# A change to a kernel

A Trainium2 kernel in raw Bass for eight cores. Each change is traced through the code before it is run; then its result is given, and at the end why.

## The inputs

From the reference program:

~~~python
kernel_name = 'mk_recurrent_d2_jaxref_r8_80c78b'
~~~

The reference program's inputs, by name, type and shape, before any split over the cores:

~~~text
L0_attn_x: float32 [1, 1024, 256]
L0_attn_Wq: float32 [256, 256]
L0_attn_bq: float32 [256]
L0_attn_Wk: float32 [256, 256]
L0_attn_bk: float32 [256]
L0_attn_Wv: float32 [256, 256]
L0_attn_bv: float32 [256]
L0_attn_Wo: float32 [256, 256]
L0_attn_bo: float32 [256]
L0_ffn_wq_gate: int32 [704, 256]
L0_ffn_s_gate: float32 [704]
L0_ffn_wq_up: int32 [704, 256]
L0_ffn_s_up: float32 [704]
L0_ffn_wq_down: int32 [256, 704]
L0_ffn_s_down: float32 [256]
L1_attn_Wq: float32 [256, 2048]
L1_attn_Wk: float32 [256, 512]
L1_attn_Wv: float32 [256, 512]
L1_attn_Wo: float32 [2048, 256]
L1_ffn_Wr: float32 [8, 256]
L1_ffn_Wg: float32 [8, 176, 256]
L1_ffn_Wu: float32 [8, 176, 256]
L1_ffn_Wd: float32 [8, 256, 176]
L1_ffn_Wsg: float32 [352, 256]
L1_ffn_Wsu: float32 [352, 256]
L1_ffn_Wsd: float32 [256, 352]
~~~

## The kernel

This version passes the check below. Parts that the changes do not touch are left out, as marked.

~~~python
from contextlib import ExitStack
from itertools import zip_longest
import numpy as np
import concourse.bass as bass
from concourse import mybir
F32, F32R = mybir.dt.float32, mybir.dt.float32r
F16, BF16, I32 = mybir.dt.float16, mybir.dt.bfloat16, mybir.dt.int32
ALU = mybir.AluOpType
ACT = mybir.ActivationFunctionType
AX = mybir.AxisListType
CORES = 8
P = 128
T = 1024
D = 256
NT = T // P
NK = D // P
HALF = 512
NC = T // HALF
EPS = 1e-5
MASKED = -3.0e38
H0, DH0 = 16, 16
SCALE0 = DH0 ** -0.5
# ... lines 23 to 31 left out
ROWS = T // CORES
ROWS_T = ROWS // NT
# ... lines 34 to 42 left out
    def sb(self, name, shape, dt):
        return self.stack.enter_context(self.nc.sbuf_tensor(self.tag + name, shape, dt))
    def ps(self, name, shape, dt=F32):
        return self.stack.enter_context(self.nc.psum_tensor(self.tag + name, shape, dt))
    def sem(self, name):
        return self.stack.enter_context(self.nc.semaphore(self.tag + name))
def f32(ap):
    return ap.bitcast(F32)
def three_pass(pe, out, terms, start=True, stop=True, check=True):
    n, last = 0, None
# ... lines 53 to 58 left out
def attention0(nc, w, x0, xn_tok, xn_hi, xn_lo, ident, zero, qz, kz, vz, wv, diag_ident, diag_mask, diag_mask_t, att):
    TH = NT // NC
    PAIR = 2
    EXTRA = 2 * DH0
    half = lambda c: slice(c * HALF, c * HALF + HALF)
# ... lines 64 to 71 stand in the diff
    MAX_UNITS = (
        (((3, 0, 512),), ((0, 0, 128), (2, 0, 384)), ((1, 0, 256),)),
# ... lines 74 to 81 left out
    NP = len(PHASES)
    COUNT = [HG * len(EXP_UNITS[c]) for _, c in PHASES]
    FIRST = [sum(COUNT[:p]) for p in range(NP)]
    ALL = sum(COUNT)
    units = [(p, u, hh) for p, (_, c) in enumerate(PHASES) for u in range(len(EXP_UNITS[c])) for hh in range(HG)]
    quads = [(p, u) for p, (_, c) in enumerate(PHASES) for u in range(len(EXP_UNITS[c]))]
    LAST_QUAD = [(FIRST[p] + COUNT[p]) // HG - 1 for p in range(NP)]
# ... lines 89 to 98 stand in the diff
    STEPS = T_STEP[-1] + 1
    width = lambda unit: sum(w for _, _, w in unit)
    ring_jobs = list(BEFORE)
    for step in range(STEPS):
        ring_jobs += [("S", step)] if step < ALL else []
# ... lines 104 to 147 stand in the diff
        m_ready, m_done = s.sem("a0_m_ready"), s.sem("a0_m_done")
        m_placed = [s.sem(f"a0_m_placed{n}") for n in range(2)]
# ... lines 150 to 152 left out
        def bank_of(job):
            return ring[ring_index[job] % NB]
# ... lines 155 to 158 left out
        def in_order(x):
            return x.rearrange("p (h a b) -> p h b a", a=2, b=2)
# ... lines 161 to 202 stand in the diff
                    for side in range(2):
                        row = 64 * side + EXTRA
# ... lines 205 to 218 stand in the diff
                for sem, group in w["loads"]:
                    sp.wait_ge(sem, 16 * len(group))
            @block.tensor
            def _(pe):
                def bank_free(job):
# ... lines 224 to 242 stand in the diff
                    last.then_inc(tab_ready, 1)
                def norm_transposed(b):
                    bank = bank_free(("X", b))
                    for t in range(PAIR * b, PAIR * b + PAIR):
                        pe.wait_ge(norm_done[t // TH], t % TH + 1)
# ... lines 248 to 251 left out
                def project(j):
                    kind, g, c = PROJ[j // 2]
                    bank = bank_free(("J", j))
                    if j % 8 == 0:
                        pe.wait_ge(w_lo_done[g], 3 * NK)
                    if j in (0, 4):
                        pe.wait_ge(lo_done, TH // PAIR * (c + 1))
# ... lines 259 to 264 stand in the diff
                        pe.wait_ge(wv_lo_done, 2)
                        pe.wait_ge(v_hi_done, 3)
                    out = bank[:, 0:D]
                    three_pass(pe, out, [(xn_hi[:, k, tok(t)], xn_lo[:, k, tok(t)], wv["wv_hi"][:, k, :], wv["wv_lo"][:, k, :])
                                         for k in range(NK)], stop=False)
                    pe.matmul(out, wv["ident_r"][:, :], wv["bv_hi"][:, :], start=False, stop=False)
                    pe.matmul(out, wv["ident_r"][:, :], wv["bv_lo"][:, :], start=False, stop=True).then_inc(v_ready, 1)
                def pieces(n):
                    p, u, hh = units[n]
                    pair, rows = where(p, hh)
# ... lines 275 to 284 stand in the diff
                        last = pe.matmul(bank[:, at:at + w_], qz[rows, i // QBLOCKS, pair, i % QBLOCKS * P:i % QBLOCKS * P + P], kz[rows, pair, k:k + w_],
                                         start=True, stop=not diag)
                        at += w_
                        if diag:
                            yield
# ... lines 290 to 297 left out
                def scores(n):
                    p, u, hh = units[n]
                    pair, rows = where(p, hh)
                    if n == FIRST[p]:
                        pe.wait_ge(m_placed[p % 2], 16 * 2 * (p // 2 + 1))
                    bank, at = bank_free(("R", n)), 0
# ... lines 304 to 318 left out
                def weighted(quad):
# ... lines 320 to 322 left out
                    if quad == 0:
                        pe.wait_ge(v_out, NT)
                        pe.wait_ge(vz_set, 1)
# ... lines 326 to 335 left out
                def maxima_transposed(p):
                    pe.wait_ge(neg_lo_done, 2 * p + 2)
                    bank = bank_free(("m", p))
                    pe.transpose(bank[0:2 * HG * QBLOCKS, 0:P], f32(neg_parts[:, p % 2, :, :, :]).rearrange("p s n r -> p (s n r)"), ident[:, :]).then_inc(m_ready, 1)
                def heads_transposed(p):
                    pe.wait_ge(o_done, p + 1)
                    bank = bank_free(("T", p))
                    for b in range(QBLOCKS):
                        last = pe.transpose(bank[:, b * P:b * P + P], o_sb[:, p % 2, b * P:b * P + P], ident[:, :])
# ... lines 345 to 351 stand in the diff
                    for p in range(NP):
                        if M_STEP[p] == step:
                            maxima_transposed(p)
# ... lines 355 to 360 stand in the diff
                    if step >= LAG_PV and (step - LAG_PV) % HG == 0 and (step - LAG_PV) // HG < len(quads):
                        weighted((step - LAG_PV) // HG)
                    for p in range(NP):
                        if T_STEP[p] == step:
# ... lines 365 to 440 stand in the diff
                    n = step - LAG
                    if 0 <= n < ALL:
                        p, u, hh = units[n]
                        w_ = width(EXP_UNITS[PHASES[p][1]][u])
                        if n == 0:
                            act.wait_ge(r_lo_done, NU)
# ... lines 447 to 458 left out
                    for p in range(NP):
                        if pv_step(LAST_QUAD[p]) + 1 == step:
                            act.wait_ge(pv_done, LAST_QUAD[p] + 1)
                            if p >= 2:
                                act.wait_ge(t_ready, p - 1)
# ... lines 464 to 498 stand in the diff
                    pool.wait_ge(neg_done, p + 1)
                    if p >= 2:
                        pool.wait_ge(m_ready, p - 1)
                    for n in range(2):
                        pool.tensor_copy(hi[n], side[n]).then_inc(neg_hi_done, 1)
# ... lines 504 to 524 stand in the diff
                    pool.tensor_copy(to, src).then_inc(masks_done, 1)
                for p in range(2, NP):
                    negated(p)
            @block.vector
            def _(dve):
                def norm_stats(c):
                    for t in range(TH * c, TH * c + TH):
                        dve.wait_ge(*w["x_loaded"][t])
                        dve.bn_stats(stats[:, t, :], x0[:, t, :]).then_inc(stats_done, 1)
                    for t in range(TH * c, TH * c + TH):
                        dve.wait_ge(stats_done, t + 1)
# ... lines 536 to 548 stand in the diff
                            step = dve.tensor_tensor(y2, y, y, ALU.mult)
                        elif n == 3:
                            step = dve.tensor_tensor(z, y2, ve, ALU.mult)
                        elif n == 4:
                            step = dve.tensor_scalar(y2, z, -0.5, 1.5, ALU.mult, ALU.add)
                        else:
                            step = dve.tensor_tensor(rstd, y, y2, ALU.mult)
                    step.then_inc(small_done, 1)
# ... lines 557 to 563 stand in the diff
                    dve.wait_ge(hi_done, b + 1)
                    dve.tensor_tensor(xn_lo[:, :, cut], bank_of(("X", b))[:, :].rearrange("p (k c) -> p k c", k=NK),
                                      f32(xn_hi[:, :, cut]), ALU.subtract).then_inc(lo_done, 1)
                def rope(j):
# ... lines 568 to 573 stand in the diff
                        dve.wait_ge(r_lo_done, u - 1)
                    q = 2 * kind + g
                    dve.scalar_tensor_tensor(terms[:, u % 2, swapped, :], bank_of(("J", j))[:, :], bias[:, swapped, q:q + 1],
                                             tab[:, swapped, half(c)], ALU.add, ALU.mult).then_inc(terms_done, 1)
                    if u < 2 and swapped:
# ... lines 579 to 619 stand in the diff
                        p, u, hh = units[step]
# ... lines 621 to 623 left out
                        dve.tensor_reduce(part[:, c, g % 2, by_side(hh), slot:slot + w_ // P],
                                          bank_of(("S", step))[:, 0:w_].rearrange("p (b x) -> p b x", x=P), AX.X,
                                          ALU.max).then_inc(max_done, 1)
                    for j in J_STEP:
                        if J_STEP[j] + 2 == step:
                            rope(j)
                    for p, (g, c) in enumerate(PHASES):
                        end = FIRST[p] + COUNT[p]
                        if step == end - 1:
# ... lines 633 to 638 left out
                        if T_STEP[p] == step:
# ... lines 640 to 643 left out
                            dve.reciprocal(rinv[:, p % 2, :, :], sums[:, :, :, DH0]).then_inc(rinv_done, 1)
# ... lines 645 to 649 left out
def out0_project1(nc, att, w0, w1, s_down, sc, x0, s_tok, xn_hi, xn_lo, x_tok, xn_tok, ident, small, kT, v, qT, gate):
    UNITS = NC * FT0
    TH = NT // NC
    TB = HALF // D
    RU = 4
    half = lambda c: slice(c * HALF, c * HALF + HALF)
# ... lines 656 to 659 left out
    KVW = KV1 * DH1
# ... lines 661 to 664 left out
    with Scope(nc) as s:
# ... lines 666 to 669 left out
        raw, w_lo = w0["raw"], w0["lo"]
        a_hi, a_lo, wo_hi, wo_lo = w0["a_hi"], w0["a_lo"], w0["wo_hi"], w0["wo_lo"]
        t1, t2, rot = (s.sb(f"b1_{n}", [P, 2, KVW], F32) for n in ("t1", "t2", "rot"))
# ... lines 673 to 679 left out
        mv = s.sb("m_mv", [P, NT, 2], F32)
        ln, power = s.sb("m_ln", [P, 5, NT], F32), s.sb("m_power", [P, 1], F32)
# ... lines 682 to 685 left out
        bank = [s.ps(f"m_bank{b}", [P, HALF]) for b in range(8)]
        aT = bank[4:8]
        A, B = bank[4:6], bank[6:8]
# ... lines 689 to 695 left out
        w_hi_done, w_lo_done = s.sem("f0_w_hi_done"), s.sem("f0_w_lo_done")
# ... lines 697 to 700 left out
        stats_done, aggr_done, small_done = s.sem("ln_stats_done"), s.sem("ln_aggr_done"), s.sem("ln_small_done")
        norm_done, power_set = s.sem("ln_norm_done"), s.sem("ln_power_set")
# ... lines 703 to 709 left out
        q_ready, terms_done, rot_done = s.sem("b1_q_ready"), s.sem("b1_terms_done"), s.sem("b1_rot_done")
        tp_ready, tp_done = s.sem("b1_tp_ready"), s.sem("b1_tp_done")
        def wait_down(engine, n):
            if n % FT0 == FT0 - 1:
                engine.wait_ge(tile_ready, TH * (n // FT0 + 1))
            else:
                engine.wait_ge(down_done, n + 1 - n // FT0)
        with nc.Block() as block:
            @block.sync
            def _(sp):
                w1["load"](sp)
                sp.wait_ge(y_ready, NT // TB)
                w1["load_last"](sp)
            @block.tensor
            def _(pe):
# ... lines 725 to 729 left out
                def attention_out(b):
                    pe.wait_ge(a_lo_done, NK * (b * TB // TH + 1))
# ... lines 732 to 735 left out
                def gate_up0(n):
                    c, t = n // FT0, n % FT0
                    if n == 0:
                        pe.wait_ge(a_lo_done, NC * NK)
                    if c == 0:
                        pe.wait_ge(w_hi_done, t + 1)
                        pe.wait_ge(w_lo_done, t + 1)
# ... lines 743 to 749 left out
                def down0(n):
                    c, t = n // FT0, n % FT0
                    pe.wait_ge(h_lo_done, n + 1)
                    if t == 0:
                        pe.wait_ge(y_done, TH // TB * (c + 1))
# ... lines 755 to 762 left out
                def norm_transposed(t):
                    pe.wait_ge(norm_done, t + 1)
# ... lines 765 to 775 left out
                def key_value(t):
# ... lines 777 to 779 left out
                    if t >= 2:
                        pe.wait_ge(terms_done, 3 * (t - 1))
# ... lines 782 to 787 left out
                def to_tp(kind, n):
# ... lines 789 to 801 left out
                    else:
                        r = n if kind == "K" else NT + n
                        pe.wait_ge(rot_done, r + 1)
# ... lines 805 to 878 left out
            def _(act):
# ... lines 880 to 897 left out
                def norm_hi(t):
                    act.wait_ge(xT_ready, t + 1)
                    act.activation(xn_hi[:, :, tok(t)], N[t % 2][:, 0:D].rearrange("p (k c) -> p k c", k=NK), ACT.Copy)\
                       .then_inc(hi_done, 1)
                def own_columns(odd):
                    act.wait_ge(lo_done, NT - 1 + odd)
                    tiles = lambda x: x.rearrange("p k (a b i) -> p k a b i", b=2, i=ROWS_T)[:, :, :, odd, :]
# ... lines 905 to 908 left out
                def values(t):
# ... lines 910 to 971 left out
            def _(pool):
# ... lines 973 to 978 left out
                def rotate(r):
                    pool.wait_ge(terms_done, 3 * r + 3)
                    if r >= 2:
                        job = ("K", r - 2) if r - 2 < NT else ("Q", r - 2 - NT)
                        pool.wait_ge(tp_ready, tp_index[job] + 1)
                    pool.tensor_tensor(rot[:, r % 2, :], t1[:, r % 2, :], t2[:, r % 2, :], ALU.add).then_inc(rot_done, 1)
                def root(c):
                    cut = slice(TH * c, TH * c + TH)
                    pool.wait_ge(small_done, 6 * c + 1)
                    if c == 0:
                        pool.wait_ge(power_set, 1)
                    pool.tensor_tensor(ln[:, 1, cut], ln[:, 0, cut], power[:, :].broadcast_to([P, TH]), ALU.pow).then_inc(small_done, 1)
# ... lines 991 to 1058 left out
                def norm_lo(t):
                    dve.wait_ge(hi_done, t + 1)
                    dve.tensor_tensor(xn_lo[:, :, tok(t)], N[t % 2][:, 0:D].rearrange("p (k c) -> p k c", k=NK),
                                      f32(xn_hi[:, :, tok(t)]), ALU.subtract).then_inc(lo_done, 1)
                def rope(r, x, table, n):
                    if r >= 2 and n == 0:
                        dve.wait_ge(rot_done, r - 1)
                    cos, sin = table[:, 0:HH], table[:, HH:3 * HH]
                    wide = lambda tab, n: tab.unsqueeze(1).broadcast_to([P, n, HH])
                    heads = x[:, 0:KVW].rearrange("p (h d) -> p h d", h=KV1)
                    swapped = t2[:, r % 2, :].rearrange("p (h d) -> p h d", h=KV1)
                    if n == 0:
                        term = dve.tensor_tensor(t1[:, r % 2, :].rearrange("p (h d) -> p h d", h=2 * KV1),
                                                 x[:, 0:KVW].rearrange("p (h d) -> p h d", h=2 * KV1),
                                                 wide(cos, 2 * KV1), ALU.mult)
                    elif n == 1:
                        term = dve.tensor_tensor(swapped[:, :, 0:HH], heads[:, :, HH:DH1], wide(sin[:, 0:HH], KV1), ALU.mult)
                    else:
                        term = dve.tensor_tensor(swapped[:, :, HH:DH1], heads[:, :, 0:HH], wide(sin[:, HH:DH1], KV1),
                                                 ALU.mult)
                    term.then_inc(terms_done, 1)
# ... lines 1080 to 1174 left out
def attention1(nc, x_tok, sel, kT, v, qT, gate, ident, ident_bf, mask, wo_dram, out):
# ... lines 1176 to 1184 left out
    RP = 4
# ... lines 1186 to 1188 left out
        wo = s.sb("a1_wo", [P, KV1 * GH1, D], F32)
        prob = s.sb("a1_prob", [P, RP, T], F32)
# ... lines 1191 to 1199 left out
        X = [s.ps(f"a1_X{b}", [P, HALF]) for b in range(2)]
# ... lines 1201 to 1205 left out
        rinv_done, norm_done, x_ready = s.sem("a1_rinv_done"), s.sem("a1_norm_done"), s.sem("a1_x_ready")
# ... lines 1207 to 1337 left out
        ident = s.sb("ident", [P, P], F32)
# ... lines 1339 to 1342 left out
        small = {"wr": s.sb("wr", [P, NK, E1], F32), "earlier": s.sb("earlier", [P, E1 * E1], F32),
                 "pick": s.sb("pick", [P, CORES], F32)}
        mask1 = s.sb("mask1", [P, T // QB], BF16)
        zero = s.sb("zero", [P, 1], F32)
        first = s.sb("first", [P, 2 * NT * D], F32)
        att = first[:, 0:NT * D].rearrange("p (t d) -> p t d", t=NT)
        x0 = first[:, NT * D:2 * NT * D].rearrange("p (t d) -> p t d", t=NT)
        v1 = first[:, :].rearrange("p (t d) -> p t d", t=NT)
        second = s.sb("second", [P, NT * D], F32)
        xn_tok = second[:, :].rearrange("p (t d) -> p t d", t=NT)
        xn_hi = s.sb("xn_hi", [P, NK, T], F32R)
        xn_lo = s.sb("xn_lo", [P, NK, T], F32R)
        wo_hi = s.sb("wo_hi", [P, NK, D], F32R)
# ... lines 1356 to 1360 left out
            qz = s0.sb("qz", [P, NC, H0 // 2, HALF], F32R)
            kz = s0.sb("kz", [P, H0 // 2, T], F32R)
            vz = s0.sb("vz", [P, NT, H0, 2 * DH0], F32)
            wv = {"wv_hi": s0.sb("wv_hi", [P, NK, D], F32R), "wv_lo": s0.sb("wv_lo", [P, NK, D], F32R),
                  "bv_hi": s0.sb("bv_hi", [P, D], F32R), "bv_lo": s0.sb("bv_lo", [P, D], F32R),
                  "ident_r": s0.sb("ident_r", [P, P], F32R)}
            raw = first[:, 0:NT * D].rearrange("p (k c) -> p k c", k=NK)
            w = {"w0": raw[:, :, 0:2 * D], "wv": raw[:, :, 2 * D:3 * D], "wo": raw[:, :, 3 * D:4 * D], "wo_hi": wo_hi, "wo_lo": wo_lo,
                 "w0_hi": s0.sb("w0_hi", [P, NK, 2, 2, 2, P], F32R), "w0_lo": s0.sb("w0_lo", [P, NK, 2, 2, 2, P], F32R),
                 "bias_rows": s0.sb("bias_rows", [4, P], F32), "bv": s0.sb("bv", [P, D], F32),
                 "mask1": s0.sb("mask1_f32", [P, T // QB], F32), "diag": s0.sb("diag_f32", [P, 3, 2, P], F32),
                 "rope_c": s0.sb("rope0_c", [P, NT, 2, DH0], F32), "rope_s": s0.sb("rope0_s", [P, NT, 2, DH0], F32)}
# ... lines 1373 to 1381 left out
            weights = [[(tiles(w["w0"])[:, k, :, g, :], tiles(a["w0"][:, :, 0:2 * D])[:, k, :, g, :]) for k in range(NK)] for g in range(2)]
# ... lines 1383 to 1470 left out
    for name, tab in (("rope0_c", c0), ("rope0_s", s0)):
# ... lines 1472 to 1481 left out
        rows = core + CORES * np.arange(ROWS)
# ... lines 1483 to 1505 left out
    x0 = x["L0_attn_x"].reshape(T, D)
# ... lines 1507 to 1532 left out
~~~

## The check

Each version is built for the chip and then run in the instruction-level simulator with its race detector on. The run must end, and the outputs must be finite and agree with the reference within bounds. A version can fail by a data race, a semaphore race, a deadlock, NaN or inf, wrong values, a read of memory that it has not written, or a refusal by the build. The simulator fills memory that was never written with NaN and refuses most reads of bytes that still belong to an earlier tile.

## Change 1, to the kernel above

~~~diff
--- before.py
+++ after.py
@@ -64,8 +64,10 @@
     tok = lambda t: slice(t * P, t * P + P)
     PROJ = tuple((kind, g, c) for g in range(2) for c in range(NC) for kind in (1, 0))
     NU = len(PROJ)
-    SIDE_PAIRS = H0 // 4
+    TP = H0 // 4
     PLACES = (((0, 0), (DH0, 0), (3 * DH0, 1)), ((0, 0), (DH0, 1), (3 * DH0, 0)))
+    DVE_COPIES = [(u, n) for u in range(2) for n in (1, 3)]
+    ACT_COPIES = [(u, n) for u in range(2) for n in (0, 2)] + [(u, n) for u in range(2, NU) for n in range(TP)]
     PHASES = ((0, 0), (1, 0), (0, 1), (1, 1), (2, 0), (2, 1), (3, 1), (3, 0))
     HG = 4
     QBLOCKS = HALF // P
@@ -89,10 +91,13 @@
     LAG = 39
     LAG_PV = LAG + 6
     NB, RING = 7, 3
-    BEFORE = [("B", n) for n in range(2 * NC + 1)] + [("X", 0), ("X", 1), ("J", 0), ("J", 1), ("X", 2), ("X", 3)] + \
-             [("J", j) for j in range(2, 8)] + [("V", t) for t in range(TH)]
-    J_STEP = {8: 2, 9: 4, 10: 8, 11: 10, 12: 15, 13: 17, 14: 22, 15: 24}
-    V_STEP = {4: 6, 5: 13, 6: 20, 7: 29}
+    TABLES = {0: (0, 0), 1: (0, 1), 3: (1, 0), 4: (1, 1)}
+    Z = lambda u: [("Z", TP * u + n) for n in range(TP)]
+    BEFORE = [("B", 0), ("B", 1), ("X", 0), ("X", 1), ("B", 2)] + [("J", j) for j in range(4)] + Z(0) + \
+             [("B", 3), ("B", 4), ("X", 2), ("X", 3)] + Z(1)
+    J_STEP = {2 * u + n: 5 * u - 9 + n for u in range(2, NU) for n in range(2)}
+    Z_STEP = {u: J_STEP[2 * u + 1] + 9 for u in range(2, NU)}
+    V_STEP = {t: 5 * t + 3 for t in range(NT)}
     pv_step = lambda quad: HG * quad + LAG_PV
     M_STEP = [FIRST[p] + COUNT[p] + 3 for p in range(NP)]
     T_STEP = [pv_step(LAST_QUAD[p]) + 3 for p in range(NP)]
@@ -104,44 +109,45 @@
         ring_jobs += [("R", step - LAG)] if 0 <= step - LAG < ALL else []
         ring_jobs += [("m", p) for p in range(NP) if M_STEP[p] == step]
         ring_jobs += [("J", j) for j in J_STEP if J_STEP[j] == step]
+        ring_jobs += [job for u in Z_STEP if Z_STEP[u] == step for job in Z(u)]
         ring_jobs += [("V", t) for t in V_STEP if V_STEP[t] == step]
         ring_jobs += [("T", p) for p in range(NP) if T_STEP[p] == step]
     ring_index = {job: r for r, job in enumerate(ring_jobs)}
     with Scope(nc) as s:
         stats = s.sb("n0_stats", [P, NT, 6], F32)
         mv = s.sb("n0_mv", [P, NT, 2], F32)
-        ln = s.sb("n0_ln", [P, 6, NT], F32)
-        warm = s.sb("n0_warm", [P, 2], F32)
+        ln = s.sb("n0_ln", [P, 5, NT], F32)
+        warm, power, one = s.sb("n0_warm", [P, 1], F32), s.sb("n0_power", [P, 1], F32), s.sb("r0_one", [P, 1], F32)
         tab = s.sb("r0_tab", [P, 2, T], F32)
         split = s.sb("r0_split", [P, 2, 2, HALF], F32R)
         bias = s.sb("r0_bias", [P, 2, 2 * NC], F32)
         prob = s.sb("a0_prob", [P, RING, HG, HALF], F32)
         terms = prob[:, 0:2, 0:2, :]
         rot = terms[:, :, 0, :]
-        bias_perm = prob[0:2 * NC, 0, 2, 0:2 * P].rearrange("q (k c) -> q k c", k=2)
+        bias_swap = prob[0:2 * NC, 0, 2, 0:P]
+        fold = prob[:, 1, 2, 0:2 * DH0]
+        pick = w["wo_hi"].rearrange("p k (n c) -> p k n c", n=2)
         tab_tok = prob[:, 2, :, :].rearrange("p a b -> p (a b)").rearrange("p (n t c) -> p n t c", n=2, t=NT)
         part = s.sb("a0_part", [P, 2, 2, HG, SLOTS], F32)
         neg = s.sb("a0_neg", [P, 2, HG * QBLOCKS], F32)
         neg_parts = s.sb("a0_neg_parts", [P, 2, 2, 2, HG // 2 * QBLOCKS], F32R)
         m_rows = s.sb("a0_m_rows", [2 * HG * QBLOCKS, 2, P], F32)
         o_sb = s.sb("a0_o_sb", [P, 2, HALF], F32)
-        ones = o_sb[0:2 * H0, 0, :]
         rinv = s.sb("a0_rinv", [P, 2, QBLOCKS, HG], F32)
         ring = [s.ps(f"a0_ring{b}", [P, HALF]) for b in range(NB)]
         O = s.ps("a0_O", [P, HALF])
         stats_done, aggr_done, small_done = s.sem("n0_stats_done"), s.sem("n0_aggr_done"), s.sem("n0_small_done")
-        sd_done, norm_done = s.sem("n0_sd_done"), [s.sem(f"n0_norm_done{c}") for c in range(NC)]
+        consts_set, one_set, norm_done = s.sem("n0_consts_set"), s.sem("r0_one_set"), [s.sem(f"n0_norm_done{c}") for c in range(NC)]
         xT_ready, hi_done, lo_done = s.sem("n0_xT_ready"), s.sem("n0_hi_done"), s.sem("n0_lo_done")
         w_hi_done, v_hi_done, wv_lo_done = s.sem("n0_w_hi_done"), s.sem("n0_v_hi_done"), s.sem("n0_wv_lo_done")
         w_lo_done = [s.sem(f"n0_w_lo_done{g}") for g in range(2)]
         wo_lo_done, zero_done, masks_done = s.sem("n0_wo_lo_done"), s.sem("n0_zero_done"), s.sem("n0_masks_done")
-        low_cleared, high_cleared, ones_set = s.sem("r0_low_cleared"), s.sem("r0_high_cleared"), s.sem("r0_ones_set")
-        ones_placed, vz_set = s.sem("r0_ones_placed"), s.sem("r0_vz_set")
+        fold_done, pick_cleared, pick_set, vz_set = s.sem("r0_fold_done"), s.sem("r0_pick_cleared"), s.sem("r0_pick_set"), s.sem("r0_vz_set")
         tab_set, tab_ready, tab_done = s.sem("r0_tab_set"), s.sem("r0_tab_ready"), s.sem("r0_tab_done")
         proj_ready, terms_done = s.sem("r0_proj_ready"), s.sem("r0_terms_done")
         rot_done, bias_set = s.sem("r0_rot_done"), s.sem("r0_bias_set")
         r_hi_done, r_lo_done = s.sem("r0_hi_done"), s.sem("r0_lo_done")
-        placed = [s.sem(f"r0_placed{u}") for u in range(NU)]
+        z_ready, z_act_done, z_dve_done = s.sem("r0_z_ready"), s.sem("r0_z_act_done"), s.sem("r0_z_dve_done")
         part_set, v_ready, v_out = s.sem("a0_part_set"), s.sem("a0_v_ready"), s.sem("a0_v_out")
         pieces_ready, max_done, neg_done = s.sem("a0_pieces_ready"), s.sem("a0_max_done"), s.sem("a0_neg_done")
         neg_hi_done, neg_lo_done = s.sem("a0_neg_hi_done"), s.sem("a0_neg_lo_done")
@@ -161,42 +167,27 @@
         def where(p, hh):
             h = HG * PHASES[p][0] + hh
             return h // 2, slice(64 * (h % 2), 64 * (h % 2) + 64)
-        def place(queue, u, n):
+        def copied(u, n):
+            if (u, n) in DVE_COPIES:
+                return z_dve_done, DVE_COPIES.index((u, n)) + 1
+            return z_act_done, ACT_COPIES.index((u, n)) + 1
+        def operand(u, n):
             kind, g, c = PROJ[u]
-            pairs = slice(SIDE_PAIRS * g, SIDE_PAIRS * g + SIDE_PAIRS)
-            for row, part in PLACES[kind]:
-                if part == n:
-                    for side in range(2):
-                        to = slice(64 * side + row, 64 * side + row + DH0)
-                        queue.dma_start(f32(qz[to, c, pairs, :] if kind == 0 else kz[to, pairs, half(c)]),
-                                        f32(split[64 * side:64 * side + 64, u % 2, n, :])).then_inc(placed[u], 16)
-        def weight_parts(x, k, g):
-            cols = lambda v, part: v[:, k, part, :, g, :]
-            src = x[:, k, :].rearrange("p (q g a m) -> p q g m a", q=2, g=2, a=SIDE_PAIRS)[:, :, g, :, :]
-            swapped = src.rearrange("p q (i e) a -> p q i e a", e=2)
-            for part, e in ((0, None), (1, 0), (1, 1)):
-                def to(v):
-                    dst = cols(v, part).rearrange("p q (m a) -> p q m a", a=SIDE_PAIRS)
-                    return dst if e is None else dst.rearrange("p q (i e) a -> p q i e a", e=2)[:, :, :, e, :]
-                yield to, src if e is None else swapped[:, :, :, 1 - e, :]
+            return kz[:, TP * g + n, half(c)] if kind else qz[:, c, TP * g + n, :]
+        def swapped(x, e):
+            return x.rearrange("p a (i e) -> p a i e", e=2)[:, :, :, e]
+        def weight_views(g):
+            raw = lambda k: w["w0"][:, k, :].rearrange("p (q g c) -> p q g c", q=2, g=2)[:, :, g, :]
+            for k in range(NK):
+                yield (lambda v, k=k: v[:, k, 0, :, g, :]), raw(k)
+                for e in range(2):
+                    yield (lambda v, k=k, e=e: swapped(v[:, k, 1, :, g, :], e)), swapped(raw(k), 1 - e)
         with nc.Block() as block:
             @block.sync
             def _(sp):
                 for sem, group in w["loads"]:
                     for out, src in group:
                         sp.dma_start(out, src).then_inc(sem, 16)
-                sp.wait_ge(ones_set, 1)
-                sp.wait_ge(low_cleared, 2)
-                sp.wait_ge(high_cleared, 1)
-                for side in range(2):
-                    row = 64 * side + EXTRA
-                    sp.dma_start(f32(kz[row:row + 2, :, :]), ones).then_inc(ones_placed, 16)
-                def unit_placed(u):
-                    if u != 1:
-                        sp.wait_ge(r_hi_done, u + 1)
-                        place(sp, u, 0)
-                    sp.wait_ge(r_lo_done, u + 1)
-                    place(sp, u, 1)
                 def maxima_placed(p):
                     g, c = PHASES[p]
                     sp.wait_ge(m_done, p + 1)
@@ -205,14 +196,7 @@
                         sp.dma_start(f32(qz[row:row + 2, c, HG // 2 * g:HG // 2 * (g + 1), :]),
                                      m_rows[HG * QBLOCKS * side:HG * QBLOCKS * (side + 1), p % 2, :])\
                             .then_inc(m_placed[p % 2], 16)
-                for u in range(5):
-                    unit_placed(u)
-                maxima_placed(0)
-                unit_placed(5)
-                maxima_placed(1)
-                unit_placed(6)
-                unit_placed(7)
-                for p in range(2, NP):
+                for p in range(NP):
                     maxima_placed(p)
                 for n in range(2):
                     sp.wait_ge(m_placed[n], 16 * NP)
@@ -224,19 +208,22 @@
                     r = ring_index[job]
                     if r >= NB:
                         kind, n = ring_jobs[r - NB]
+                        if kind == "Z":
+                            pe.wait_ge(*copied(n // TP, n % TP))
+                            return ring[r % NB]
                         pe.wait_ge({"B": tab_done, "X": lo_done, "J": terms_done, "V": v_out, "S": max_done, "R": exp_done,
                                     "m": m_done, "T": att_done}[kind], n + 1)
                     return ring[r % NB]
                 def table_transposed(n):
-                    c, a = n // 2, n % 2
+                    c, a = TABLES[n] if n != 2 else (0, 0)
                     bank = bank_free(("B", n))
-                    if n == 2 * NC:
-                        pe.wait_ge(bias_set, 3)
-                        for k in range(2):
-                            last = pe.transpose(bank[:, 2 * NC * k:2 * NC * k + 2 * NC], bias_perm[:, k, :], ident[0:2 * NC, 0:2 * NC])
+                    if n == 2:
+                        pe.wait_ge(bias_set, 2)
+                        for k, rows in enumerate((w["bias_rows"][:, :], bias_swap)):
+                            last = pe.transpose(bank[:, 2 * NC * k:2 * NC * k + 2 * NC], rows, ident[0:2 * NC, 0:2 * NC])
                         last.then_inc(tab_ready, 1)
                         return
-                    pe.wait_ge(tab_set, 2 * a + 2)
+                    pe.wait_ge(tab_set, 2 * c + a + 1)
                     for i in range(TH):
                         last = pe.transpose(bank[:, tok(i)], tab_tok[:, a, TH * c + i, :],
                                             ident[:, :])
@@ -259,6 +246,19 @@
                     three_pass(pe, bank[:, :], [(w["w0_hi"][:, k, j % 2, kind, g, :], w["w0_lo"][:, k, j % 2, kind, g, :],
                                                  xn_hi[:, k, half(c)], xn_lo[:, k, half(c)]) for k in range(NK)])\
                         .then_inc(proj_ready, 1)
+                def spread(u):
+                    kind, g, c = PROJ[u]
+                    if u == 0:
+                        pe.wait_ge(pick_set, 6)
+                    pe.wait_ge(r_lo_done, u + 1)
+                    banks = [bank_free(job) for job in Z(u)]
+                    for part in range(2):
+                        for n, bank in enumerate(banks):
+                            rows = slice(2 * DH0 * n, 2 * DH0 * n + 2 * DH0)
+                            last = pe.matmul(bank[:, :], pick[rows, kind, part, :], split[rows, u % 2, part, :],
+                                             start=part == 0, stop=part == 1)
+                            if part == 1:
+                                last.then_inc(z_ready, 1)
                 def values(t):
                     bank = bank_free(("V", t))
                     if t == 0:
@@ -275,10 +275,11 @@
                     if n == FIRST[p]:
                         g, c = PHASES[p]
                         if p == 0:
-                            pe.wait_ge(ones_placed, 32)
                             pe.wait_ge(masks_done, 3)
-                        for k in range(2):
-                            pe.wait_ge(placed[4 * (g // 2) + 2 * c + k], 16 * 6)
+                        for v in range(2 * c + 2):
+                            if v % 2 == 0 or v == 2 * c + 1:
+                                for m in range(2):
+                                    pe.wait_ge(*copied(4 * (g // 2) + v, 2 * (g % 2) + m))
                     bank, at = bank_free(("S", n)), 0
                     for i, k, w_ in MAX_UNITS[PHASES[p][1]][u]:
                         diag = (i + 1) * P == k + w_
@@ -345,7 +346,10 @@
                     last.then_inc(t_ready, 1)
                 pe.wait_ge(*w["ident_loaded"])
                 for kind, n in BEFORE:
-                    {"B": table_transposed, "X": norm_transposed, "J": project, "V": values}[kind](n)
+                    if kind != "Z":
+                        {"B": table_transposed, "X": norm_transposed, "J": project}[kind](n)
+                    elif n % TP == 0:
+                        spread(n // TP)
                 for step in range(STEPS):
                     for _ in zip_longest(pieces(step) if step < ALL else (), scores(step - LAG) if 0 <= step - LAG < ALL else ()):
                         pass
@@ -355,6 +359,9 @@
                     for j in J_STEP:
                         if J_STEP[j] == step:
                             project(j)
+                    for u in Z_STEP:
+                        if Z_STEP[u] == step:
+                            spread(u)
                     for t in V_STEP:
                         if V_STEP[t] == step:
                             values(t)
@@ -365,76 +372,77 @@
                             heads_transposed(p)
             @block.scalar
             def _(act):
-                def deviation(c):
-                    cut = slice(TH * c, TH * c + TH)
-                    act.wait_ge(small_done, 6 * c + 1)
-                    act.activation(ln[:, 1, cut], ln[:, 0, cut], ACT.Sqrt).then_inc(sd_done, 1)
                 def norm_hi(b):
                     act.wait_ge(xT_ready, b + 1)
                     act.activation(xn_hi[:, :, b * PAIR * P:(b + 1) * PAIR * P],
                                    bank_of(("X", b))[:, :].rearrange("p (k c) -> p k c", k=NK), ACT.Copy).then_inc(hi_done, 1)
                 def table_out(n):
                     act.wait_ge(tab_ready, n + 1)
-                    if n == 2 * NC:
+                    if n == 2:
                         act.activation(bias[:, :, :].rearrange("p s q -> p (s q)"), bank_of(("B", n))[:, 0:4 * NC], ACT.Copy).then_inc(tab_done, 1)
                     else:
-                        act.activation(tab[:, n % 2, half(n // 2)], bank_of(("B", n))[:, :], ACT.Copy).then_inc(tab_done, 1)
+                        c, a = TABLES[n]
+                        act.activation(tab[:, a, half(c)], bank_of(("B", n))[:, :], ACT.Copy).then_inc(tab_done, 1)
                 def rotated_hi(u):
                     act.wait_ge(rot_done, u + 1)
                     if u >= 2:
-                        act.wait_ge(placed[u - 2], 16 * 6)
+                        act.wait_ge(z_ready, TP * (u - 1))
                     act.activation(split[:, u % 2, 0, :], rot[:, u % 2, :], ACT.Copy).then_inc(r_hi_done, 1)
-                    if u == 1:
-                        act.wait_ge(r_hi_done, u + 1)
-                        place(act, u, 0)
+                def operands_out(u):
+                    kind = PROJ[u][0]
+                    for v, n in ACT_COPIES:
+                        if v == u:
+                            act.wait_ge(z_ready, TP * (u + 1))
+                            act.activation(operand(u, n), bank_of(("Z", TP * u + n))[:, :], ACT.Identity, bias=one[:, :] if kind else zero[:, :])\
+                               .then_inc(z_act_done, 1)
                 def weights_hi(g):
-                    for k in range(NK):
-                        for to, src in weight_parts(w["w0"], k, g):
-                            act.activation(to(w["w0_hi"]), src, ACT.Copy).then_inc(w_hi_done, 1)
+                    for to, src in weight_views(g):
+                        act.activation(to(w["w0_hi"]), src, ACT.Copy).then_inc(w_hi_done, 1)
                 def value_out(t):
                     act.wait_ge(v_ready, t + 1)
                     act.activation(vz[:, t, :, 0:DH0], bank_of(("V", t))[:, 0:D].rearrange("p (h d) -> p h d", h=H0), ACT.Copy)\
                        .then_inc(v_out, 1)
                 for out, src in w["small_loads"]:
                     act.dma_start(out, src).then_inc(w["small_loaded"], 16)
-                act.wait_ge(zero_done, 1)
-                act.activation(warm[:, 0:1], zero[:, :], ACT.Sqrt)
+                act.wait_ge(consts_set, 2)
+                act.wait_ge(one_set, 3)
+                act.activation(warm[:, 0:1], zero[:, :], ACT.Exp, scale=SCALE0)
                 act.wait_ge(*w["w0_loaded"])
                 weights_hi(0)
-                deviation(0)
                 act.wait_ge(*w["rope_loaded"])
-                for n, table in enumerate((w["rope_c"][:, :, 1, :], w["rope_s"][:, :, 1, :])):
-                    for side in range(2):
-                        act.activation(tab_tok[:, n, :, 64 * side:64 * side + 64].rearrange("p t (d a) -> p t d a", a=SIDE_PAIRS),
-                                       table.unsqueeze(3).broadcast_to([P, NT, DH0, SIDE_PAIRS]), ACT.Copy).then_inc(tab_set, 1)
+                for c in range(NC):
+                    tiles = slice(TH * c, TH * c + TH)
+                    for n, table in enumerate((w["rope_c"][:, tiles, 1, :], w["rope_s"][:, tiles, 1, :])):
+                        act.activation(tab_tok[:, n, tiles, :].rearrange("p t (h d) -> p t h d", d=DH0),
+                                       table.unsqueeze(2).broadcast_to([P, TH, P // DH0, DH0]), ACT.Copy).then_inc(tab_set, 1)
+                table_out(0)
+                table_out(1)
                 norm_hi(0)
                 norm_hi(1)
-                for n in range(2 * NC + 1):
-                    table_out(n)
-                deviation(1)
-                rotated_hi(0)
-                norm_hi(2)
-                norm_hi(3)
+                table_out(2)
                 act.wait_ge(*w["wv_loaded"])
                 act.activation(wv["wv_hi"][:, :, :], w["wv"], ACT.Copy).then_inc(v_hi_done, 1)
                 act.activation(wv["bv_hi"][:, :], w["bv"][:, :], ACT.Copy).then_inc(v_hi_done, 1)
                 act.activation(wv["ident_r"][:, :], ident[:, :], ACT.Copy).then_inc(v_hi_done, 1)
+                rotated_hi(0)
                 rotated_hi(1)
+                operands_out(0)
+                table_out(3)
+                table_out(4)
+                norm_hi(2)
+                norm_hi(3)
+                operands_out(1)
                 act.wait_ge(*w["w1_loaded"])
                 weights_hi(1)
-                rotated_hi(2)
-                value_out(0)
-                value_out(1)
-                rotated_hi(3)
-                value_out(2)
-                value_out(3)
-                act.wait_ge(*w["rest_loaded"])
-                act.activation(w["wo_hi"][:, :, :], w["wo"], ACT.Copy).then_inc(v_hi_done, 1)
-                act.activation(warm[:, 1:2], zero[:, :], ACT.Exp, scale=SCALE0)
                 for step in range(STEPS):
-                    for u in range(4, NU):
+                    for u in range(2, NU):
                         if J_STEP[2 * u + 1] + 4 == step:
                             rotated_hi(u)
+                        if Z_STEP[u] + 1 == step:
+                            operands_out(u)
+                    if step == Z_STEP[NU - 1] + 2:
+                        act.wait_ge(*w["rest_loaded"])
+                        act.activation(w["wo_hi"][:, :, :], w["wo"], ACT.Copy).then_inc(v_hi_done, 1)
                     for t in V_STEP:
                         if V_STEP[t] + 1 == step:
                             value_out(t)
@@ -464,35 +472,38 @@
                             act.activation(o_sb[:, p % 2, :], O[:, :], ACT.Copy).then_inc(o_done, 1)
             @block.gpsimd
             def _(pool):
-                pool.memset(zero[:, :], 0.0).then_inc(zero_done, 1)
-                pool.memset(ones, 1.0).then_inc(ones_set, 1)
-                pool.memset(f32(kz[:, 0:H0 // 4, :]), 0.0).then_inc(low_cleared, 1)
-                pool.memset(f32(qz[:, :, :, :]), 0.0).then_inc(low_cleared, 1)
+                pool.memset(zero[:, :], 0.0).then_inc(consts_set, 1)
+                pool.memset(power[:, :], -0.5).then_inc(consts_set, 1)
+                pool.memset(f32(pick[:, :, :, :]), 0.0).then_inc(pick_cleared, 1)
                 pool.memset(part[:, :, :, :, :], MASKED).then_inc(part_set, 1)
-                rows = w["bias_rows"][:, :]
+                pool.memset(vz[:, :, :, DH0:2 * DH0], 1.0).then_inc(vz_set, 1)
+                def root(c):
+                    cut = slice(TH * c, TH * c + TH)
+                    pool.wait_ge(small_done, 6 * c + 1)
+                    pool.tensor_tensor(ln[:, 1, cut], ln[:, 0, cut], power[:, :].broadcast_to([P, TH]), ALU.pow).then_inc(small_done, 1)
                 pool.wait_ge(*w["bias_loaded"])
-                pool.tensor_copy(bias_perm[:, 0, :].rearrange("q (m a) -> q m a", a=SIDE_PAIRS),
-                                 rows.rearrange("q (a m) -> q m a", a=SIDE_PAIRS)).then_inc(bias_set, 1)
                 for e in range(2):
-                    pool.tensor_copy(bias_perm[:, 1, :].rearrange("q (i e a) -> q i e a", e=2, a=SIDE_PAIRS)[:, :, e, :],
-                                     rows.rearrange("q (a i e) -> q i e a", e=2, a=SIDE_PAIRS)[:, :, 1 - e, :]).then_inc(bias_set, 1)
+                    pool.tensor_copy(bias_swap.rearrange("q (i e) -> q i e", e=2)[:, :, e],
+                                     w["bias_rows"][:, :].rearrange("q (i e) -> q i e", e=2)[:, :, 1 - e]).then_inc(bias_set, 1)
+                pool.wait_ge(fold_done, 1)
+                pool.wait_ge(pick_cleared, 1)
+                for kind in range(2):
+                    for row, n in PLACES[kind]:
+                        pool.tensor_copy(pick[:, kind, n, :].rearrange("p (s c) -> p s c", s=2)[:, :, row:row + DH0],
+                                         fold.rearrange("p (s d) -> p s d", s=2)).then_inc(pick_set, 1)
                 def rotated(u):
-                    if u >= 2:
-                        pool.wait_ge(terms_done, 2 * u + 2)
-                        pool.tensor_tensor(rot[:, u % 2, :], terms[:, u % 2, 0, :], terms[:, u % 2, 1, :], ALU.add)\
-                            .then_inc(rot_done, 1)
+                    pool.wait_ge(terms_done, 2 * u + 2)
+                    pool.tensor_tensor(rot[:, u % 2, :], terms[:, u % 2, 0, :], terms[:, u % 2, 1, :], ALU.add)\
+                        .then_inc(rot_done, 1)
                     pool.wait_ge(r_hi_done, u + 1)
                     if u >= 2:
-                        pool.wait_ge(placed[u - 2], 16 * 6)
+                        pool.wait_ge(z_ready, TP * (u - 1))
                     pool.tensor_tensor(split[:, u % 2, 1, :], rot[:, u % 2, :], f32(split[:, u % 2, 0, :]), ALU.subtract)\
                         .then_inc(r_lo_done, 1)
                 def weights_lo(g):
-                    n = 3 * NK * g
-                    for k in range(NK):
-                        for to, src in weight_parts(w["w0"], k, g):
-                            n += 1
-                            pool.wait_ge(w_hi_done, n)
-                            pool.tensor_tensor(to(w["w0_lo"]), src, to(f32(w["w0_hi"])), ALU.subtract).then_inc(w_lo_done[g], 1)
+                    for n, (to, src) in enumerate(weight_views(g)):
+                        pool.wait_ge(w_hi_done, 3 * NK * g + n + 1)
+                        pool.tensor_tensor(to(w["w0_lo"]), src, to(f32(w["w0_hi"])), ALU.subtract).then_inc(w_lo_done[g], 1)
                 def negated(p):
                     side = [by_slot(neg[:, p % 2, HG // 2 * QBLOCKS * n:HG // 2 * QBLOCKS * (n + 1)]) for n in range(2)]
                     hi, lo = ([in_order(neg_parts[:, p % 2, n, part, :]) for n in range(2)] for part in range(2))
@@ -504,21 +515,23 @@
                     for n in range(2):
                         pool.wait_ge(neg_hi_done, 2 * p + n + 1)
                         pool.tensor_tensor(lo[n], side[n], f32(hi[n]), ALU.subtract).then_inc(neg_lo_done, 1)
-                rotated(0)
+                root(0)
+                root(1)
                 pool.wait_ge(*w["diag_loaded"])
                 for to, src in w["casts"]:
                     pool.tensor_copy(to, src).then_inc(masks_done, 1)
-                rotated(1)
+                pool.wait_ge(v_hi_done, 2)
+                pool.tensor_tensor(wv["wv_lo"][:, :, :], w["wv"], f32(wv["wv_hi"][:, :, :]), ALU.subtract).then_inc(wv_lo_done, 1)
+                pool.tensor_tensor(wv["bv_lo"][:, :], w["bv"][:, :], f32(wv["bv_hi"][:, :]), ALU.subtract).then_inc(wv_lo_done, 1)
+                weights_lo(1)
                 rotated(2)
                 rotated(3)
-                weights_lo(1)
+                negated(0)
                 rotated(4)
-                negated(0)
                 rotated(5)
                 negated(1)
                 rotated(6)
                 rotated(7)
-                pool.memset(vz[:, :, :, DH0:2 * DH0], 1.0).then_inc(vz_set, 1)
                 pool.wait_ge(v_hi_done, 4)
                 pool.tensor_tensor(w["wo_lo"][:, :, :], w["wo"], f32(w["wo_hi"][:, :, :]), ALU.subtract).then_inc(wo_lo_done, 1)
                 for to, src in w["late_casts"]:
@@ -536,13 +549,10 @@
                         dve.bn_aggr(mv[:, t, :], stats[:, t, :]).then_inc(aggr_done, 1)
                 def small(c, n):
                     cut = slice(TH * c, TH * c + TH)
-                    ve, sd, y, y2, z, rstd = (ln[:, j, cut] for j in range(6))
+                    ve, y, y2, z, rstd = (ln[:, j, cut] for j in range(5))
                     if n == 0:
                         dve.wait_ge(aggr_done, TH * (c + 1))
                         step = dve.tensor_scalar(ve, mv[:, cut, 1], EPS, None, ALU.add)
-                    elif n == 1:
-                        dve.wait_ge(sd_done, c + 1)
-                        step = dve.reciprocal(y, sd)
                     else:
                         dve.wait_ge(small_done, 6 * c + n)
                         if n == 2:
@@ -557,7 +567,7 @@
                 def normed(t):
                     c = t // TH
                     dve.wait_ge(small_done, 6 * c + 6)
-                    dve.tensor_scalar(xn_tok[:, t, :], x0[:, t, :], mv[:, t, 0:1], ln[:, 5, t:t + 1],
+                    dve.tensor_scalar(xn_tok[:, t, :], x0[:, t, :], mv[:, t, 0:1], ln[:, 4, t:t + 1],
                                       ALU.subtract, ALU.mult).then_inc(norm_done[c], 1)
                 def norm_lo(b):
                     cut = slice(b * PAIR * P, (b + 1) * PAIR * P)
@@ -568,6 +578,8 @@
                     u, swapped = j // 2, j % 2
                     kind, g, c = PROJ[u]
                     if j == 0:
+                        dve.wait_ge(tab_done, 3)
+                    if j == 4:
                         dve.wait_ge(tab_done, 2 * NC + 1)
                     dve.wait_ge(proj_ready, j + 1)
                     if u >= 2 and not swapped:
@@ -579,41 +591,53 @@
                         dve.wait_ge(terms_done, j + 1)
                         dve.tensor_tensor(rot[:, u % 2, :], terms[:, u % 2, 0, :], terms[:, u % 2, 1, :], ALU.add)\
                             .then_inc(rot_done, 1)
+                def rotated_lo(u):
+                    dve.wait_ge(r_hi_done, u + 1)
+                    dve.tensor_tensor(split[:, u % 2, 1, :], rot[:, u % 2, :], f32(split[:, u % 2, 0, :]), ALU.subtract)\
+                       .then_inc(r_lo_done, 1)
+                def operand_out(u, n):
+                    dve.wait_ge(z_ready, TP * (u + 1))
+                    dve.tensor_scalar(operand(u, n), bank_of(("Z", TP * u + n))[:, :], one[:, :] if PROJ[u][0] else zero[:, :],
+                                      None, ALU.add).then_inc(z_dve_done, 1)
                 def weights_lo_first():
-                    n = 0
-                    for k in range(NK):
-                        for to, src in weight_parts(w["w0"], k, 0):
-                            n += 1
-                            dve.wait_ge(w_hi_done, n)
-                            dve.tensor_tensor(to(w["w0_lo"]), src, to(f32(w["w0_hi"])), ALU.subtract).then_inc(w_lo_done[0], 1)
-                dve.memset(f32(kz[:, H0 // 4:H0 // 2, :]), 0.0).then_inc(high_cleared, 1)
+                    for n, (to, src) in enumerate(weight_views(0)):
+                        dve.wait_ge(w_hi_done, n + 1)
+                        dve.tensor_tensor(to(w["w0_lo"]), src, to(f32(w["w0_hi"])), ALU.subtract).then_inc(w_lo_done[0], 1)
+                dve.memset(one[:, :], 0.0).then_inc(one_set, 1)
+                dve.wait_ge(one_set, 1)
+                for side in range(2):
+                    dve.memset(one[64 * side + EXTRA:64 * side + EXTRA + 2, :], 1.0).then_inc(one_set, 1)
+                dve.wait_ge(*w["ident_loaded"])
+                dve.tensor_reduce(fold, ident[:, :].rearrange("p (a c) -> p c a", c=2 * DH0), AX.X, ALU.add).then_inc(fold_done, 1)
                 norm_stats(0)
                 small(0, 0)
                 weights_lo_first()
-                for n in range(1, 6):
+                for n in range(2, 6):
                     small(0, n)
                 for t in range(TH):
                     normed(t)
+                norm_lo(0)
+                norm_lo(1)
                 norm_stats(1)
                 small(1, 0)
-                norm_lo(0)
-                small(1, 1)
-                norm_lo(1)
+                dve.wait_ge(consts_set, 2)
+                dve.wait_ge(one_set, 3)
+                rope(0)
+                rope(1)
+                rotated_lo(0)
                 for n in range(2, 6):
                     small(1, n)
                 for t in range(TH, NT):
                     normed(t)
-                rope(0)
-                rope(1)
+                rope(2)
+                rope(3)
+                operand_out(0, 1)
+                rotated_lo(1)
+                operand_out(0, 3)
                 norm_lo(2)
                 norm_lo(3)
-                for j in range(2, 4):
-                    rope(j)
-                dve.wait_ge(v_hi_done, 2)
-                dve.tensor_tensor(wv["wv_lo"][:, :, :], w["wv"], f32(wv["wv_hi"][:, :, :]), ALU.subtract).then_inc(wv_lo_done, 1)
-                dve.tensor_tensor(wv["bv_lo"][:, :], w["bv"][:, :], f32(wv["bv_hi"][:, :]), ALU.subtract).then_inc(wv_lo_done, 1)
-                for j in range(4, 8):
-                    rope(j)
+                operand_out(1, 1)
+                operand_out(1, 3)
                 dve.wait_ge(part_set, 1)
                 for step in range(STEPS):
                     if step < ALL:
~~~

### Trace

1. The diff, hunk by hunk.
- Constants: `TP` = 4 replaces `SIDE_PAIRS`. `DVE_COPIES` and `ACT_COPIES` are new.
- Schedule: `TABLES`, `Z`, `BEFORE`, `J_STEP`, `Z_STEP` and `V_STEP` are new or changed, and `ring_jobs` gains `Z` jobs.
- Buffers: `ln` has 5 rows; `power`, `one`, `bias_swap`, `fold` and `pick` (over `wo_hi`) are new. `z_ready`, `z_act_done` and `z_dve_done` replace `placed`.
- Helpers and sync queue: `copied`, `operand` and `weight_views` appear. The placement DMAs and the ones DMA go; `maxima_placed` stays.
- PE: `bank_free` has a Z branch, tables are renumbered, `spread(u)` is new, and the waits in `pieces` change.
- ACT: `deviation` goes, `operands_out` comes, and `wo_hi` is converted inside the loop.
- Pool: `root`, the pick build, `rotated` from u=2, and `wv_lo`.
- DVE: `one`, `fold`, `rotated_lo`, `operand_out` and a new prologue order.

2. Spread arithmetic. `fold[p, c]` sums ident over a, so it is 1 where p%32 == c. Copied into `pick[:, kind, n, s, row+d]`, it gives out[64s+row+d] = split[32n+16s+d]. That is head 2n+s of the group, going to pair `TP*g+n` on side s. The natural weight order `(q g c)` matches. Rows 0, 16 and 48 take the hi and lo parts as `PLACES` says. `one` adds 1.0 at partitions 32, 33, 96 and 97 of K, replacing the old ones DMA. Q gets zero there until `maxima_placed`. The values are right.

3. Do row tiles collide in a bank during `spread`? Matmul n uses rows 32n..32n+31 and its own bank, and both parts of one n share a row tile. The PSUM rule in the Trainium skill forbids different row tiles in one bank at the same time. `bank_free(job) for job in Z(u)` hands out four distinct banks, so that is met.

4. rstd. `small(c,0)` brings `small_done` to 6c+1, `root(c)` to 6c+2, and n=2..5 to 6c+6. `normed` reads `ln[:, 4, ...]`, which is the fifth name, `rstd`. `power` is written and read on Pool; between them stands `pool.wait_ge(pick_cleared, 1)`, whose memset was issued after power's. Each core passes through its share in order, so power is complete by then.

5. `pick` lies over `wo_hi`. The conversion runs at `Z_STEP[7] + 2` = 38, after `operands_out(7)` at 37 has waited for `z_ready` 32. All spread reads are then finished, and the overwrite is ordered.

6. Prologue ring, NB = 7. The jobs are B0,B1,X0,X1,B2,J0,J1 on banks 0-6, J2 on 0, J3 on 1, Z0-3 on 2-5, B3 on 6, B4 on 0, X2 on 1, X3 on 2 and Z4-7 on 3-6. X3 waits for Z0's ACT copy, and Z4 for Z1's DVE copy, `z_dve_done` 1. Z6 waits for Z3's, which is 2. DVE runs `rope(3)`, `operand_out(0,1)`, `rotated_lo(1)`, `operand_out(0,3)`, `norm_lo(2)`. ACT runs `rotated_hi(1)`, `operands_out(0)`, `table_out(3)`, `table_out(4)`, `norm_hi(2)`. PE passes Z0-3 on `r_lo_done` 1, and Z4-7 on 2. No cycle arises here.

7. Split buffer reuse. `rotated_hi(2)` waits for `z_ready` 4, by which time both parts of spread(0) are read. `r_lo_done` is incremented by DVE to 2 and then by Pool; Pool's third needs `terms_done` 6, which DVE reaches after its own `rotated_lo(1)`. The counts stay ordered.

8. Step numbers in the loop. `J_STEP[2u+n] = 5u-9+n` gives J4:1, J5:2, J6:6, J7:7, J8:11, J9:12. `Z_STEP[2] = J_STEP[5] + 9` = 11. `V_STEP` is 3, 8, 13. `rope(j)` runs on DVE at `J_STEP[j] + 2`: J4 at 3, J6 at 8, J8 at 13.

9. Question: does a later S job need a J bank before DVE has reached its rope? Distance from J4 at step 1: S2, J5, S3, V0, S4, S5, S6 is seven, so S6 waits for `terms_done` 5, given at DVE step 3. From J6: S7, J7, S8, V1, S9, S10, S11, so S11 waits for rope(6), at step 8. Both are met in time.

10. Now J8, at step 11. The ring appends S11, J8, then `Z(2)`, four jobs, because `Z_STEP[2]` is also 11. Let J8 have index r. Then Z8..Z11 are r+1..r+4, S12 is r+5, J9 is r+6 and S13 is r+7. No V falls at 11 or 12. No R job exists before step 39. No m falls there either: three units in `MAX_UNITS[0]` fit the 1280 causal columns, which need at least three 512-wide banks, so `M_STEP[0]` is at least 15. S13 therefore takes J8's bank.

11. PE at step 13: `bank, at = bank_free(("S", n)), 0` looks up `ring_jobs[r - NB]` = ("J", 8) and executes `pe.wait_ge(terms_done, 9)` before any matmul of S13. `terms_done` rises once per rope, so 9 needs `rope(8)`.

12. DVE at step 13: the body first issues `dve.tensor_reduce(... bank_of(("S", step)) ...)` for S13, and only afterwards `for j in J_STEP: if J_STEP[j] + 2 == step: rope(j)`. The wait line before the reduce is left out, but the reduce consumes S13's finished pieces, counted by `pieces_ready`. Earlier DVE steps cannot supply it: step 12 has no rope at all, and rope(7) ran at step 9.

13. Could another engine raise `terms_done`? Its only printed increments in this function are in `rope`, on DVE. Thus PE waits for rope(8), rope(8) is queued behind reduce S13, and reduce S13 waits for PE. The cycle does not depend on timing.

14. Could the run stop earlier? At step 11, Z8 reuses J7 (rope at step 9), Z9 S8, Z10 V1 (ACT step 9) and Z11 S9. Then S12 reuses S10, and J9 S11. All these are released before step 13. Pool's rotated(2) and rotated(3) need terms 6 and 8, from steps 4 and 9. ACT's rotated_hi calls stand at 6 and 11. Step 13 is the first blockage.

15. Weighing: the spread arithmetic, reciprocal root, aliases and prologue hold. Four Z jobs inserted between J8 and J9 shorten the bank distance so that S13 needs J8's bank in the very step whose reduce precedes rope(8). The forecast is a certain deadlock at step 13.

Verdict before the run: it deadlocks (chance of passing: 3 in 100).

### Result

The version deadlocked.

~~~text
DeadlockException: Deadlock detected!
simulate(): machine quiescent with 5 timeline(s) still parked — deadlock:
  Core 0: PE waits for DVE, DVE waits for PE.
  Core 0: PE is stuck at I-367 (EventSemaphore, just before kernel.py:286): r0_terms_done (Sem137) is 8 and must be >= 9. DVE I-2994 (TensorScalarPtr, kernel.py:588) would add 1, but comes 4 instructions after I-2990, where DVE is stuck; 7 more instructions would add to it.
  Core 0: DVE is stuck at I-2990 (EventSemaphore, just before kernel.py:648): a0_pieces_ready (Sem148) is 13 and must be >= 14. PE I-370 (Matmult, kernel.py:294) would add 1, but comes 3 instructions after I-367, where PE is stuck; 146 more instructions would add to it.
  Core 0: ACT is stuck at I-2111 (EventSemaphore, just before kernel.py:403): a0_v_ready (Sem146) is 2 and must be >= 3. PE I-379 (Matmult, kernel.py:271) would add 1, but comes 12 instructions after I-367, where PE is stuck; 5 more instructions would add to it.
  Core 0: SP is stuck at I-72 (EventSemaphore, just before kernel.py:196): a0_m_done (Sem154) is 0 and must be >= 1. ACT I-2114 (Activation, kernel.py:465) would add 1, but comes 3 instructions after I-2111, where ACT is stuck; 7 more instructions would add to it.
  Core 0: PL is stuck at I-2748 (EventSemaphore, just before kernel.py:496): r0_terms_done (Sem137) is 8 and must be >= 10. DVE I-2994 (TensorScalarPtr, kernel.py:588) would add 1, but comes 4 instructions after I-2990, where DVE is stuck; 7 more instructions would add to it.
~~~

## Trying a fix

Steps 10 to 13 of the trace already found this fault. PE at I-367 needs `r0_terms_done` 9 and has 8; DVE at I-2990 needs `a0_pieces_ready` 14 and has 13. A repair can keep fewer than seven jobs from J8 through S13, for every later unit too, so `Z_STEP` is moved.

~~~diff
--- before.py
+++ after.py
@@ -97,5 +97,5 @@
              [("B", 3), ("B", 4), ("X", 2), ("X", 3)] + Z(1)
     J_STEP = {2 * u + n: 5 * u - 9 + n for u in range(2, NU) for n in range(2)}
-    Z_STEP = {u: J_STEP[2 * u + 1] + 9 for u in range(2, NU)}
+    Z_STEP = {u: J_STEP[2 * u + 1] + 8 for u in range(2, NU)}
     V_STEP = {t: 5 * t + 3 for t in range(NT)}
     pv_step = lambda quad: HG * quad + LAG_PV
~~~

The spreads now fall at steps 10, 15, up to 35, before each even J. From J8 to S13 stand only S12, J9 and S13, and the jobs that reuse J8, J9 and the Z banks come after their releases. Spread(u) still follows `rotated_hi(u)` by four steps, and the added m0 and m1 fit. The remaining risk is a race or value fault that the deadlock hid in the later layers or in the aliases, since much code is left out. Chance of passing: 82 in 100.

The patched version passed the check.

The passing run confirms that the `+ 8` cures the cycle; the patched version was not run on a chip. Each spread gives up one step of distance from `rotated_hi`: four steps, formerly five. "before each even J" holds at steps 10 to 25 only, as no J follows 30 or 35. That m0 and m1 fit rests on the left-out `EXP_UNITS`. Issuing `rope` ahead of the reduce is another place, untested.

## Why change 1 failed

The rule comes from the code: a wait must not need an increment queued behind an instruction that depends on that wait. Before the change the ring had no Z jobs, so a J job kept its bank well past the step of its rope. A chip would hang as well, since the waits are real semaphore waits and the Trainium skill calls VectorE's queue strict FIFO.

The trace in hindsight. The forecast was right. Steps 10 to 13 decided it, and they hold. The message settles step 12, which inferred a left-out wait line: DVE does stop before the reduce. It also bears out step 14, that nothing blocks before step 13. The patched version keeps the spread arithmetic, the pick alias and the prologue order of steps 2 to 7; in the simulator these hold.

To carry over. When jobs are added to a shared bank ring at fixed steps, recount which job gets each bank. Then check that the instruction which frees a bank is not queued, on its own engine, behind anything that needs, directly or through other engines, the result of the job that takes the bank next.
